# A change to a kernel

A Trainium2 kernel in raw Bass. Each change is traced through the code before it is run; then its result is given, and at the end why.

## The inputs

From the reference program:

~~~python
kernel_name = 'mk_seq_preln_d1_jaxref_r4_5ae320'
_drawn_inputs = setup_inputs
def setup_inputs(seed: int=0):
    np.random.seed(seed)
    _w = jnp.asarray
    def _L0_attn_setup():
        import jax, jax.numpy as jnp
        import numpy as np
        B, N, DIM, H, DH = (1, 512, 256, 16, 64)
        EPS = 0.001
        def _split_heads(t):
            b, n, _ = t.shape
            return t.reshape(b, n, H, DH).transpose(0, 2, 1, 3)
        key = jax.random.key(seed)
        ks = jax.random.split(key, 6)
        x = jax.random.normal(ks[0], (B, N, DIM), dtype=jnp.float32)
        scale = 1.0 / np.sqrt(DIM)
        Wq = jax.random.normal(ks[1], (DIM, H * DH), dtype=jnp.float32) * scale
        Wk = jax.random.normal(ks[2], (DIM, H * DH), dtype=jnp.float32) * scale
        Wv = jax.random.normal(ks[3], (DIM, H * DH), dtype=jnp.float32) * scale
        Wo = jax.random.normal(ks[4], (H * DH, DIM), dtype=jnp.float32) * (1.0 / np.sqrt(H * DH))
        bo = jax.random.normal(ks[5], (DIM,), dtype=jnp.float32) * 0.01
        return {'x': x, 'Wq': Wq, 'Wk': Wk, 'Wv': Wv, 'Wo': Wo, 'bo': bo}
    _L0_attn_in = _L0_attn_setup()
    def _L0_ffn_setup():
        import jax, jax.numpy as jnp
        import numpy as np
        BLOCK = 16
        _GRID = jnp.array([0.0, 0.5, 1.0, 1.5, 2.0, 3.0, 4.0, 6.0], dtype=jnp.float32)
        _MID = jnp.array([0.25, 0.75, 1.25, 1.75, 2.5, 3.5, 5.0], dtype=jnp.float32)
        def fp4_quant_dequant(x):
            shape = x.shape
            xb = x.reshape(shape[:-1] + (shape[-1] // BLOCK, BLOCK))
            scale = jnp.max(jnp.abs(xb), axis=-1, keepdims=True) / 6.0
            scale = jnp.maximum(scale, jnp.float32(1e-12))
            xn = xb / scale
            idx = jnp.searchsorted(_MID, jnp.abs(xn))
            q = _GRID[idx] * jnp.sign(xn) * scale
            return q.reshape(shape)
        def fp4_linear(x, w):
            xq = fp4_quant_dequant(x)
            wq = fp4_quant_dequant(w)
            return jnp.einsum('bsk,nk->bsn', xq, wq)
        key = jax.random.key(seed)
        k1, k2, k3, k4 = jax.random.split(key, 4)
        H, I = (256, 704)
        x = jax.random.normal(k1, (4, 1024, H), dtype=jnp.float32)
        w_gate = jax.random.normal(k2, (I, H), dtype=jnp.float32) * 0.02
        w_up = jax.random.normal(k3, (I, H), dtype=jnp.float32) * 0.02
        w_down = jax.random.normal(k4, (H, I), dtype=jnp.float32) * 0.02
        return {'x': x, 'w_gate': w_gate, 'w_up': w_up, 'w_down': w_down}
    _L0_ffn_in = _L0_ffn_setup()
    _d = {'L0_attn_x': _L0_attn_in['x'], 'L0_attn_Wq': _L0_attn_in['Wq'], 'L0_attn_Wk': _L0_attn_in['Wk'], 'L0_attn_Wv': _L0_attn_in['Wv'], 'L0_attn_Wo': _L0_attn_in['Wo'], 'L0_attn_bo': _L0_attn_in['bo'], 'L0_ffn_w_gate': _L0_ffn_in['w_gate'], 'L0_ffn_w_up': _L0_ffn_in['w_up'], 'L0_ffn_w_down': _L0_ffn_in['w_down']}
    _x0 = _d['L0_attn_x']
    _d['L0_attn_x'] = jax.random.normal(jax.random.fold_in(jax.random.key(seed), 1), (16, 512, 256), dtype=_x0.dtype)
    del _x0
    return _d
def setup_inputs(seed=0):
    import zlib
    import numpy as np
    out = dict(_drawn_inputs(seed))
    spreads = {}
    factors = {'L0_attn_bo': 5.269}
    for name, (base, spread) in spreads.items():
        noise = np.random.default_rng([zlib.crc32(name.encode()), seed]).standard_normal(out[name].shape)
        drawn = base * np.exp(spread * noise) if base else spread * noise
        out[name] = jnp.asarray(drawn.astype(out[name].dtype))
    for name, factor in factors.items():
        out[name] = (out[name] * factor).astype(out[name].dtype)
    return out
~~~

## The kernel

This version passes the check below. Parts that the changes do not touch are left out, as marked.

~~~python
from contextlib import ExitStack
import concourse.bass as bass
from concourse import mybir
ALU = mybir.AluOpType
ACT = mybir.ActivationFunctionType
AX = mybir.AxisListType
F32 = mybir.dt.float32
F32R = mybir.dt.float32r
I32 = mybir.dt.int32
BF16 = mybir.dt.bfloat16
P = 128
HALF = 2
# ... lines 13 to 19 left out
class Banks:
    def __init__(self, table):
        self.table = table
        self.last = {}
    def take(self, pe, key, seq, sem, value):
        k = self.table[key]
        if k in self.last:
            was, count, at = self.last[k]
            pe.wait_ge(was, count(at))
        self.last[k] = (sem, value, seq)
        return k
def in_turn(keys, banks):
    return {key: n % banks for n, key in enumerate(keys)}
def build_program(nc, x, Wq, Wk, Wv, Wo, bo, w_gate, w_up, w_down, out):
    SEQS, N, DIM = x.shape
    INNER = Wq.shape[1]
    FFN = w_gate.shape[0]
    DH = 64
    HEADS = INNER // DH
    PAIRS = HEADS // 2
    CHUNKS = N // P
    UNITS = CHUNKS // HALF
    ALL_CHUNKS = SEQS * CHUNKS
    ALL_HALVES = SEQS * UNITS
    KD = DIM // P
# ... lines 45 to 47 left out
    FH = FFN // 2
    VW = DH + 1
    XB, HB = DIM // FP4_BLOCK, FFN // FP4_BLOCK
    HALF_PAIRS = PAIRS // 2
# ... lines 52 to 56 left out
    with ExitStack() as ctx:
        def sb(name, shape, dt=F32):
            return ctx.enter_context(nc.sbuf_tensor(name, shape, dt))
        def sem(name):
            return ctx.enter_context(nc.semaphore(name))
        def sems(name, n):
            return [sem(f"{name}{k}") for k in range(n)]
        wqk_hi, wqk_lo = sb("wqk_hi", [P, KD, 2 * INNER], F32R), sb("wqk_lo", [P, KD, 2 * INNER], F32R)
        wv_hi, wv_lo = sb("wv_hi", [P, KD, INNER], F32R), sb("wv_lo", [P, KD, INNER], F32R)
        wo_hi, wo_lo = sb("wo_hi", [P, KI, DIM], F32R), sb("wo_lo", [P, KI, DIM], F32R)
        wg_hi, wg_lo = sb("wg_hi", [P, KD, FFN], F32R), sb("wg_lo", [P, KD, FFN], F32R)
# ... lines 68 to 74 stand in the diff
        x_bias = [sb(f"x_bias{k}", [P, HALF, DIM]) for k in range(2)]
        stats1 = sb("stats1", [P, HALF, 6])
        mv1 = sb("mv1", [P, HALF, 2])
        var1 = sb("var1", [P, HALF])
# ... lines 79 to 89 stand in the diff
        attnT_hi, attnT_lo = sb("attnT_hi", [P, KI, P], F32R), sb("attnT_lo", [P, KI, P], F32R)
        x2 = sb("x2", [P, CHUNKS, DIM])
# ... lines 92 to 99 left out
        xqT_hi, xqT_lo = sb("xqT_hi", [P, KD, P], F32R), sb("xqT_lo", [P, KD, P], F32R)
# ... lines 101 to 107 left out
        hqT_hi, hqT_lo = sb("hqT_hi", [P, KF, P], F32R), sb("hqT_lo", [P, KF, P], F32R)
        out_sb = sb("out_sb", [P, 2, DIM])
# ... lines 110 to 116 stand in the diff
        ffn_w_loaded = sems("ffn_w_loaded", 3)
        ffn_w_step = sem("ffn_w_step")
# ... lines 119 to 125 stand in the diff
            sem("ln1_stats"), sem("ln1_mean"), sem("ln1_var"), sem("ln1_rstd"), sem("ln1_shift"), sem("xn_ready"))
        x_bias_ready = sem("x_bias_ready")
        xT_turned, xT_hi_ready, xT_ready = sem("xT_turned"), sem("xT_hi_ready"), sem("xT_ready")
        qk_projected, qk_relu, qk_ready = sem("qk_projected"), sem("qk_relu"), sem("qk_ready")
        v_projected, v_ready = sem("v_projected"), sem("v_ready")
        scores_done, probs_ready = sem("scores_done"), sem("probs_ready")
        k_turned, k_ready = sem("k_turned"), sem("k_ready")
        av_done, den_ready, attn_ready = sem("av_done"), sem("den_ready"), sem("attn_ready")
        kv_done, state_ready = sem("kv_done"), sem("state_ready")
        attn_turned, attnT_hi_ready, attnT_ready = sem("attn_turned"), sem("attnT_hi_ready"), sem("attnT_ready")
        wo_done, x2_ready = sem("wo_done"), sem("x2_ready")
        ln2_stats, ln2_mean, ln2_var, ln2_rstd, ln2_shift, xn2_ready = (
            sem("ln2_stats"), sem("ln2_mean"), sem("ln2_var"), sem("ln2_rstd"), sem("ln2_shift"), sem("xn2_ready"))
        x_amax_ready, x_scale_ready, x_inv_ready, x_scaled_ready = (
            sem("x_amax_ready"), sem("x_scale_ready"), sem("x_inv_ready"), sem("x_scaled_ready"))
        x_square_ready, x_round, x_grid_ready, xq_ready = (
            sem("x_square_ready"), sem("x_round"), sem("x_grid_ready"), sem("xq_ready"))
        xq_turned, xqT_hi_ready, xqT_ready = sem("xq_turned"), sem("xqT_hi_ready"), sem("xqT_ready")
        gate_done, up_done = sem("gate_done"), sem("up_done")
        silu_ready, hid_ready = sem("silu_ready"), sem("hid_ready")
        h_amax_ready, h_scale_ready, h_inv_ready, h_scaled_ready = (
            sem("h_amax_ready"), sem("h_scale_ready"), sem("h_inv_ready"), sem("h_scaled_ready"))
        h_square_ready, h_round, h_grid_ready, hq_ready = (
            sem("h_square_ready"), sem("h_round"), sem("h_grid_ready"), sem("hq_ready"))
        hq_turned, hqT_hi_ready, hqT_ready = sem("hq_turned"), sem("hqT_hi_ready"), sem("hqT_ready")
        down_done, out_ready = sem("down_done"), sem("out_ready")
        out_stored = sems("out_stored", 2)
# ... lines 153 to 158 left out
        def run_steps(step):
# ... lines 160 to 162 left out
            for c in range(3):
                step(SEQS, c)
        keys = []
        for c in range(CHUNKS):
            odd, update = c % 2 == 1, c < CHUNKS - 1
            keys += [("x", c, 0)] * (not odd) + [("scores", c, n) for n in range(4)]
# ... lines 169 to 171 left out
            for n in range(2):
                keys += [("qk", c, 2 * n), ("qk", c, 2 * n + 1)] * odd + [("hq", c, n)]
# ... lines 174 to 180 stand in the diff
        for key in keys:
            if key[0] in ("av", "kv") and key[2] % 2 == 0 and len(spread) % 8 == 7:
                spread.append(("none", len(spread), 0))
# ... lines 184 to 191 stand in the diff
        JOBS_AT = {(0, "attend"): (0,), (0, "update"): (1,), (0, "end"): (2,), (1, "scores"): (3,),
                   (1, "project"): (4,), (1, "end"): (5,), (2, "scores"): (6,), (2, "attend"): (7,)}
# ... lines 194 to 201 left out
        def ffn_turns(job):
# ... lines 203 to 209 left out
            lo, hi = 2 * j * P, min((2 * j + 2) * P, FFN)
            return [
                ([(r * DIM + kt * P, kt * 2 + r) for kt in range(KD) for r in range(2)],
                 (wg_hi, wg_lo) if which == "gate" else (wu_hi, wu_lo),
                 (slice(0, KD), slice(lo, hi)),
                 lambda t, n=hi - lo: t[:].rearrange("p (k r) n -> p k (r n)", k=KD)[:, :, 0:n])
            ]
        def as_rows(t, k):
            return t.rearrange("p (k n) -> p k n", k=k)
# ... lines 219 to 225 stand in the diff
            (as_rows(flat_slots(x2[:]), 4), wo_hi[:, 4:8, :], wo_lo[:, 4:8, :]),
        ]
        block = ctx.enter_context(nc.Block())
        @block.sync
        def _(sp):
# ... lines 231 to 235 left out
            load_x(0, 0)
            wq_rows = Wq.rearrange("(k p) n -> p k n", p=P)
# ... lines 238 to 244 stand in the diff
                which, j, _ = ffn_jobs[n]
                stage, loaded = w_stage[n % 3], ffn_w_loaded[n % 3]
# ... lines 247 to 252 left out
                pair = stage[:, 0:2 * DIM].rearrange("p (r k) -> p r k", r=2)
                if (2 * j + 2) * P <= FFN:
                    sp.dma_start(pair, w[2 * j * P:(2 * j + 2) * P, :].rearrange("(r p) k -> p r k", p=P)
                                 ).then_inc(loaded, 16)
                else:
                    sp.wait_ge(cleared, 1)
# ... lines 259 to 268 stand in the diff
                         ).then_inc(bias_loaded, 16)
            for n in range(1, len(ffn_jobs)):
                load_ffn_weight(n)
            def step(b, c):
                g, u = CHUNKS * b + c, UNITS * b + c // 2
# ... lines 274 to 282 left out
        def _(pe):
            banks = Banks(bank_of)
            def product(dst, lhs_at, rhs_at, k_tiles, first=False, last=False):
                for kt in range(k_tiles):
                    at = pe.matmul(dst, lhs_at(kt), rhs_at(kt), start=first and kt == 0,
                                   stop=last and kt == k_tiles - 1)
# ... lines 289 to 341 stand in the diff
                for n in range(2):
                    k = banks.take(pe, ("k", c, n), b, k_ready, lambda b, n=n: 2 * ((CHUNKS - 1) * b + c) + n + 1)
                    for j in range(4):
                        last = pe.transpose(turn[k][:, j, :], qkT[:, PAIRS + 4 * n + j, t * P:(t + 1) * P], ident[:])
                    last.then_inc(k_turned, 1)
            def attend(b, c, g, u):
                pe.wait_ge(v_ready, 4 * (u + 1))
                if c:
                    pe.wait_ge(state_ready, (CHUNKS - 1) * b + c)
                v = v1[c // 2]
# ... lines 352 to 379 stand in the diff
                for n in range(2):
                    k = banks.take(pe, ("kv", c, n), b, state_ready, lambda b: (CHUNKS - 1) * b + c + 1)
                    for j in range(HALF_PAIRS):
                        pair = HALF_PAIRS * n + j
                        for odd in range(2):
                            last = pe.matmul(bank[k][DH * odd:DH * odd + DH, j * VW:(j + 1) * VW],
                                             k_tok[:, pair * P + DH * odd:pair * P + DH * odd + DH],
                                             v[:, c % 2, 2 * pair + odd, :],
                                             start=j == 0, stop=True, skip_group_check=True)
                last.then_inc(kv_done, 1)
            def turn_attn(b, c, g, n):
# ... lines 391 to 397 stand in the diff
                dst = bank[k][:, 0:DIM]
                pe.wait_ge(attnT_hi_ready, 2 * (g + 1))
                product(dst, lambda kt: attnT_hi[:, kt, :], lambda kt: wo_hi[:, kt, :], KI, first=True)
                product(dst, lambda kt: attnT_hi[:, kt, :], lambda kt: wo_lo[:, kt, :], KI)
                pe.wait_ge(attnT_ready, 2 * (g + 1))
                product(dst, lambda kt: attnT_lo[:, kt, :], lambda kt: wo_hi[:, kt, :], KI, last=True
# ... lines 404 to 410 left out
            def gate_up(b, c, g, half):
                cols = slice(half * FH, (half + 1) * FH)
                pe.wait_ge(xqT_hi_ready, g + 1)
                for s, (w_hi, w_lo, done, used) in enumerate(((wg_hi, wg_lo, gate_done, silu_ready),
# ... lines 415 to 417 left out
                    dst = bank[k][:, 0:FH]
# ... lines 419 to 423 left out
            def turn_hq(b, c, g, n):
# ... lines 425 to 427 left out
                for kt in range(k0, k1):
                    last = pe.transpose(turn[k][:, kt - k0, :], hq[:, kt * P:(kt + 1) * P], ident[:])
                last.then_inc(hq_turned, 1)
            def down(b, c, g):
                k = banks.take(pe, ("down", c, 0), b, out_ready, lambda b: CHUNKS * b + c - 2)
                dst = bank[k][:, 0:DIM]
                pe.wait_ge(hqT_hi_ready, 2 * (g + 1))
                product(dst, lambda kt: hqT_hi[:, kt, :], lambda kt: wd_hi[:, kt, :], KF, first=True)
                product(dst, lambda kt: hqT_hi[:, kt, :], lambda kt: wd_lo[:, kt, :], KF)
# ... lines 437 to 448 stand in the diff
                    pe.wait_ge(ffn_w_quantized, job + 1)
                    for m, (blocks, *_) in enumerate(ffn_turns(ffn_jobs[job])):
                        m += first_turn_of(job)
                        k = banks.take(pe, W_BANKS[m], 0, ffn_w_ready, lambda b, m=m: m + 1)
                        for col, place in blocks:
                            last = pe.transpose(turn[k][:, place, :], hq[:, col:col + P], ident[:])
                        last.then_inc(ffn_w_turned, 1)
            def step(b, c):
                g, u = CHUNKS * b + c, UNITS * b + c // 2
# ... lines 458 to 504 left out
                if now:
                    if g == 0:
                        pe.wait_ge(wo_w_ready, 2)
# ... lines 508 to 511 left out
        def _(act):
            def flat(t):
                return t.rearrange("p j t -> p (j t)")
            def evacuate_v(c, u, t, par, first=0):
                for n in range(2):
                    act.wait_ge(v_projected, 4 * u + 2 * t + n + 1)
                    act.activation(v1[par][:, t, n * 8:n * 8 + 8, 0:DH],
                                   bank[bank_of["v", c, first + n]][:].rearrange("p (h e) -> p h e", e=DH),
                                   ACT.Copy).then_inc(v_ready, 1)
            def relu_qk(c, u, n):
                m = QK_ORDER[n]
                act.wait_ge(qk_projected, PAIRS * u + n + 1)
                act.activation(flat(qkT[:, 2 * m:2 * m + 2, :]), bank[bank_of["qk", c, n]][:], ACT.Relu
# ... lines 525 to 531 stand in the diff
                act.activation(hi, src, ACT.Copy).then_inc(attn_w_hi, 1)
            def high_ffn_weights(jobs):
                for job in jobs:
                    for m, (_, (hi, _), (rows, cols), part) in enumerate(ffn_turns(ffn_jobs[job])):
                        m += first_turn_of(job)
                        act.wait_ge(ffn_w_turned, m + 1)
                        act.activation(hi[:, rows, cols], part(turn[bank_of[W_BANKS[m]]]),
                                       ACT.Copy).then_inc(ffn_w_hi, 1)
            def normalize_x(u, par):
                act.wait_ge(ln1_shift, u + 1)
                for t in range(HALF):
# ... lines 543 to 545 left out
            def square_weights(job):
                act.wait_ge(ffn_w_step, 4 * job + 4)
                cols = ffn_jobs[job][2]
                act.activation(w_square[:, job % 2, 0:cols], w_stage[job % 3][:, 0:cols], ACT.Square,
# ... lines 550 to 556 stand in the diff
            normalize_x(1, 1)
            for n in range(3):
                relu_qk("first", 0, n)
            square_weights(0)
            for n in range(3, 5):
                relu_qk("first", 0, n)
            square_weights(1)
            for n in range(5, 7):
                relu_qk("first", 0, n)
            square_weights(2)
            relu_qk("first", 0, 7)
            def tail(b, c):
                g = CHUNKS * b + c
                def high_xq():
                    act.wait_ge(xq_turned, g - 1)
                    act.activation(flat(xqT_hi[:]), flat(turn[bank_of["xq", c, 0]][:, 0:KD, :]),
                                   ACT.Copy).then_inc(xqT_hi_ready, 1)
# ... lines 574 to 578 left out
                def high_hq(n):
                    k0, k1 = HQ_GROUPS[n]
                    act.wait_ge(hq_turned, 2 * (g - 3) + n + 1)
                    act.activation(flat(hqT_hi[:, k0:k1, :]), flat(turn[bank_of["hq", c, n]][:, 0:k1 - k0, :]),
                                   ACT.Copy).then_inc(hqT_hi_ready, 1)
# ... lines 584 to 610 left out
            def step(b, c):
# ... lines 612 to 620 left out
                def high_attn(n):
                    act.wait_ge(attn_turned, 2 * g + n + 1)
                    act.activation(flat(attnT_hi[:, 4 * n:4 * n + 4, :]), flat(turn[bank_of["attn", c, n]][:]),
                                   ACT.Copy).then_inc(attnT_hi_ready, 1)
                def high_hq(n):
                    k0, k1 = HQ_GROUPS[n]
                    act.wait_ge(hq_turned, 2 * (g - 3) + n + 1)
                    act.activation(flat(hqT_hi[:, k0:k1, :]), flat(turn[bank_of["hq", c, n]][:, 0:k1 - k0, :]),
                                   ACT.Copy).then_inc(hqT_hi_ready, 1)
                def high_xq():
                    act.wait_ge(xq_turned, g - 1)
                    act.activation(flat(xqT_hi[:]), flat(turn[bank_of["xq", c, 0]][:, 0:KD, :]),
                                   ACT.Copy).then_inc(xqT_hi_ready, 1)
# ... lines 634 to 643 left out
                if now and c < CHUNKS - 1:
                    for n in range(2):
                        act.wait_ge(k_turned, 2 * ((CHUNKS - 1) * b + c) + n + 1)
                        act.activation(k_tok[:, n * 512:(n + 1) * 512], flat(turn[bank_of["k", c, n]][:]),
                                       ACT.Copy).then_inc(k_ready, 1)
# ... lines 649 to 691 left out
                    normalize_x(u + 2, c // 2)
                high_ffn_weights(jobs_at(g, "end"))
# ... lines 694 to 708 stand in the diff
                pool.wait_ge(ln1_rstd, u + 1)
                pool.tensor_tensor(shift1[:], minus_mean1[:], rstd1[:], ALU.mult).then_inc(ln1_shift, 1)
            def add_bias(u, par):
# ... lines 712 to 714 left out
                pool.tensor_tensor(x_bias[par][:], x_in[par][:],
                                   bias_row[:].rearrange("p (a d) -> p a d", a=1).broadcast_to([P, HALF, DIM]),
# ... lines 717 to 725 left out
            def scale_weights(jobs):
                for job in jobs:
                    cols = ffn_jobs[job][2]
# ... lines 729 to 734 left out
            def add_eps(u, n):
                at = qkT[:, 2 * QK_ORDER[n]:2 * QK_ORDER[n] + 2, :].rearrange("p j t -> p (j t)")
                pool.wait_ge(qk_relu, PAIRS * u + n + 1)
                pool.tensor_scalar(at, at, QK_EPS, 1.0, ALU.add, ALU.mult).then_inc(qk_ready, 1)
# ... lines 739 to 747 left out
            def step(b, c):
# ... lines 749 to 792 left out
        def _(dve):
            def flat(t):
                return t.rearrange("p j t -> p (j t)")
# ... lines 796 to 799 left out
            def low(dst, src, hi, sem, value, done):
                dve.wait_ge(sem, value)
                dve.tensor_tensor(dst, src, hi.bitcast(F32), ALU.subtract).then_inc(done, 1)
            def ln1_begin(u, par):
# ... lines 804 to 806 left out
                for t in range(HALF):
                    last = dve.bn_stats(stats1[:, t, :], x_in[par][:, t, :])
                last.then_inc(ln1_stats, 1)
            def ln1_var_of(u):
                for t in range(HALF):
                    last = dve.bn_aggr(mv1[:, t, :], stats1[:, t, :])
                last.then_inc(ln1_mean, 1)
                dve.wait_ge(ln1_mean, u + 1)
# ... lines 815 to 821 stand in the diff
                                  ).then_inc(amax_ready, 1)
                dve.wait_ge(amax_ready, g + 1)
# ... lines 824 to 826 left out
            def round_scale(scaled, src, inv, n, inv_ready, scaled_ready, g):
                dve.wait_ge(inv_ready, g + 1)
                dve.scalar_tensor_tensor(blocks(scaled), blocks(src), -TIE_DOWN, each(inv, n, FP4_BLOCK), ALU.mult,
# ... lines 830 to 837 left out
            dve.memset(state[:], 0.0)
            for k in range(2):
                last = dve.memset(v1[k][:, :, :, DH:VW], 1.0)
            last = dve.memset(w_stage[2][:, DIM:2 * DIM], 0.0)
            last.then_inc(cleared, 1)
# ... lines 843 to 856 stand in the diff
                tile = w_stage[job % 3][:, 0:cols]
                amax, scale, inv = h_amax[:, 0:nb], w_scales[job % 4][:, 0:nb], h_inv[:, 0:nb]
                at = 4 * job
# ... lines 860 to 864 left out
                dve.wait_ge(ffn_w_step, at + 1)
# ... lines 866 to 868 left out
                dve.wait_ge(ffn_w_step, at + 2)
                dve.reciprocal(inv, scale).then_inc(ffn_w_step, 1)
                dve.wait_ge(ffn_w_step, at + 3)
                dve.scalar_tensor_tensor(blocks(tile), blocks(tile), -TIE_DOWN, each(inv, nb, FP4_BLOCK), ALU.mult,
                                         ALU.mult).then_inc(ffn_w_step, 1)
            def quantize_end(job):
                cols = ffn_jobs[job][2]
# ... lines 876 to 881 left out
            def low_ffn_weights(jobs):
                for job in jobs:
                    for m, (_, (hi, lo), (rows, cols), part) in enumerate(ffn_turns(ffn_jobs[job])):
                        m += first_turn_of(job)
                        low(lo[:, rows, cols], part(turn[bank_of[W_BANKS[m]]]), hi[:, rows, cols],
                            ffn_w_hi, m + 1, ffn_w_ready)
# ... lines 888 to 896 stand in the diff
            quantize_begin(2)
            quantize_end(1)
            quantize_end(2)
            def step(b, c):
                g, u = CHUNKS * b + c, UNITS * b + c // 2
# ... lines 902 to 904 left out
                def is_step(n):
# ... lines 906 to 914 stand in the diff
                        flat(attnT_hi[:, 4 * n:4 * n + 4, :]), attnT_hi_ready, 2 * g + n + 1, attnT_ready)
                def low_hq(n):
                    k0, k1 = HQ_GROUPS[n]
                    low(flat(hqT_lo[:, k0:k1, :]), flat(turn[bank_of["hq", c, n]][:, 0:k1 - k0, :]),
                        flat(hqT_hi[:, k0:k1, :]), hqT_hi_ready, 2 * (g - 3) + n + 1, hqT_ready)
                def add_state():
                    got = side_by_side("kv", c, 0)
                    held = state[:].rearrange("p (n j) e -> p n (j e)", n=2)
                    dve.wait_ge(kv_done, (CHUNKS - 1) * b + c + 1)
                    if c == 0:
                        dve.tensor_copy(held, got).then_inc(state_ready, 1)
                    else:
                        dve.tensor_tensor(held, held, got, ALU.add).then_inc(state_ready, 1)
                def round_h(n):
                    round_end(h_scaled[:], h_square[:], h_square_ready, h_round, h_grid_ready, n)
                def normalize(half):
# ... lines 931 to 937 stand in the diff
                                      ALU.mult).then_inc(attn_ready, 1)
# ... lines 939 to 941 left out
                def low_xq():
                    low(flat(xqT_lo[:]), flat(turn[bank_of["xq", c, 0]][:, 0:KD, :]), flat(xqT_hi[:]),
# ... lines 944 to 965 left out
                def residual():
# ... lines 967 to 969 left out
                    dve.tensor_tensor(out_sb[:, c % 2, :], bank[bank_of["down", c, 0]][:, 0:DIM],
                                      x2[:, (c - 3) % CHUNKS, :], ALU.add).then_inc(out_ready, 1)
# ... lines 972 to 1098 left out
~~~

## The check

Each version is built for the chip and then run in the instruction-level simulator with its race detector on. The run must end, and the outputs must be finite and agree with the reference within bounds. A version can fail by a data race, a semaphore race, a deadlock, NaN or inf, wrong values, a read of memory that it has not written, or a refusal by the build. The simulator fills memory that was never written with NaN and refuses most reads of bytes that still belong to an earlier tile.

## Change 1, to the kernel above

~~~diff
--- before.py
+++ after.py
@@ -68,7 +68,8 @@
         wu_hi, wu_lo = sb("wu_hi", [P, KD, FFN], F32R), sb("wu_lo", [P, KD, FFN], F32R)
         wd_hi, wd_lo = sb("wd_hi", [P, KF, DIM], F32R), sb("wd_lo", [P, KF, DIM], F32R)
         ident = sb("ident", [P, P])
-        causal = sb("causal", [P, P])
+        ident_swapped = sb("ident_swapped", [P, P])
+        causal = sb("causal", [P, 3 * DH])
         bias_row = sb("bias_row", [P, DIM])
         minus_half = sb("minus_half", [P, HALF])
         x_in = [sb(f"x_in{k}", [P, HALF, DIM]) for k in range(2)]
@@ -79,11 +80,11 @@
         rstd1, shift1 = sb("rstd1", [P, HALF]), sb("shift1", [P, HALF])
         minus_mean1, minus_mean2 = sb("minus_mean1", [P, HALF]), sb("minus_mean2", [P, 1])
         xn = sb("xn", [P, HALF, DIM])
-        xT_hi, xT_lo = sb("xT_hi", [P, KD, HALF * P], F32R), sb("xT_lo", [P, KD, HALF * P], F32R)
+        xT_hi, xT_lo = sb("xT_hi", [P, KD, HALF, 3 * DH], F32R), sb("xT_lo", [P, KD, HALF, 3 * DH], F32R)
         qkT = sb("qkT", [P, 2 * PAIRS, HALF * P])
         v1 = [sb(f"v1_{k}", [P, HALF, HEADS, VW]) for k in range(2)]
         k_tok = sb("k_tok", [P, INNER])
-        probs = sb("probs", [P, HEADS, P])
+        probs_banks = sb("probs", [P, 4, 6 * DH])
         state = sb("state", [P, PAIRS, VW])
         inv_den = sb("inv_den", [P, HEADS])
         attn = sb("attn", [P, INNER])
@@ -110,7 +111,7 @@
         banks_all = ctx.enter_context(nc.psum_tensor("bank", [P, 8, 512], F32))
         bank = [banks_all[:, k, :] for k in range(8)]
         turn = [t.rearrange("p (j t) -> p j t", t=P) for t in bank]
-        attn_w_loaded = sems("attn_w_loaded", 5)
+        attn_w_loaded = sems("attn_w_loaded", 6)
         wv_hi_ready, attn_w_hi, attn_w_ready, wo_w_ready = (
             sem("wv_hi_ready"), sem("attn_w_hi"), sem("attn_w_ready"), sem("wo_w_ready"))
         bias_loaded = sem("bias_loaded")
@@ -119,7 +120,7 @@
         ffn_w_square, ffn_w_grid = sem("ffn_w_square"), sem("ffn_w_grid")
         ffn_w_quantized = sem("ffn_w_quantized")
         ffn_w_turned, ffn_w_hi, ffn_w_ready = sem("ffn_w_turned"), sem("ffn_w_hi"), sem("ffn_w_ready")
-        zeroed, constants_ready = sem("zeroed"), sem("constants_ready")
+        zeroed, masked, constants_ready = sem("zeroed"), sem("masked"), sem("constants_ready")
         cleared = sem("cleared")
         x_loaded = sems("x_loaded", 2)
         ln1_stats, ln1_mean, ln1_var, ln1_rstd, ln1_shift, xn_ready = (
@@ -174,7 +175,7 @@
             for n in range(2):
                 keys += [("gate_up", c, 2 * n), ("gate_up", c, 2 * n + 1), ("attn", c, n)]
             keys += [("qk", c, n) for n in range(4, PAIRS) if odd] + [("down", c, 0), ("wo", c, 0)]
-        QK_ORDER = [0, 4, 1, 5, 2, 6, 3, 7]
+        QK_ORDER = [0, 4, 2, 6, 1, 5, 3, 7]
         first = [("x", "first", 0)] + [("v", "first", n) for n in range(2 * HALF)]
         first += [("qk", "first", n) for n in range(PAIRS)]
         spread = []
@@ -184,8 +185,23 @@
             spread.append(key)
         spread += [("none", len(spread) + k, 0) for k in range(-len(spread) % 8)]
         bank_of = {**in_turn(first, 8), **in_turn(spread, 8)}
-        def probs_slot(head):
-            return (head // 8 * 2 + head % 2) * 4 + head % 8 // 2
+        def key_rows(pair, late):
+            at = DH * ((pair >= PAIRS // 2) != late)
+            return slice(at, at + DH)
+        def query_rows(pair, late):
+            at = DH * ((pair % 2 == 1) != late)
+            return slice(at, at + DH)
+        def early_cols(pair):
+            at = pair % 2 * 3 * DH
+            return slice(at, at + DH)
+        def late_cols(pair):
+            at = pair % 2 * 3 * DH + (1 + pair // (PAIRS // 2)) * DH
+            return slice(at, at + DH)
+        def key_order(pair):
+            return slice(DH, 3 * DH) if pair >= PAIRS // 2 else slice(0, P)
+        def key_cols(t, pair, late):
+            at = t * P + DH * ((pair >= PAIRS // 2) != late)
+            return slice(at, at + DH)
         ffn_jobs = [(which, j, 2 * DIM) for which in ("gate", "up") for j in range(KF // 2)]
         GATE_UP_JOBS = len(ffn_jobs)
         ffn_jobs += [("down", r, FFN) for r in range(KD)]
@@ -219,7 +235,8 @@
         def flat_slots(t):
             return t.rearrange("p a t -> p (a t)")
         attn_weights = [
-            (as_rows(flat_slots(probs[:]), KD), wv_hi[:], wv_lo[:]),
+            (flat_slots(probs_banks[:])[:, 0:INNER], wv_hi[:, 0, :], wv_lo[:, 0, :]),
+            (k_tok[:], wv_hi[:, 1, :], wv_lo[:, 1, :]),
             (as_rows(flat_slots(qkT[:, 0:PAIRS, :]), KD), wqk_hi[:, :, 0:INNER], wqk_lo[:, :, 0:INNER]),
             (as_rows(flat_slots(qkT[:, PAIRS:2 * PAIRS, :]), KD), wqk_hi[:, :, INNER:], wqk_lo[:, :, INNER:]),
             (as_rows(attn[:], 4), wo_hi[:, 0:4, :], wo_lo[:, 0:4, :]),
@@ -238,7 +255,7 @@
             wk_rows = Wk.rearrange("(k p) n -> p k n", p=P)
             wv_rows = Wv.rearrange("(k p) n -> p k n", p=P)
             wo_rows = Wo.rearrange("(k p) n -> p k n", p=P)
-            rows = [wv_rows, wq_rows, wk_rows, wo_rows[:, 0:4, :], wo_rows[:, 4:8, :]]
+            rows = [wv_rows[:, 0, :], wv_rows[:, 1, :], wq_rows, wk_rows, wo_rows[:, 0:4, :], wo_rows[:, 4:8, :]]
             def load_attn_weight(n):
                 sp.dma_start(attn_weights[n][0], rows[n]).then_inc(attn_w_loaded[n], 16)
             def load_ffn_weight(n):
@@ -259,10 +276,10 @@
                     rest = FFN - (2 * j + 1) * P
                     sp.dma_start(pair[:, 0, :], w[2 * j * P:(2 * j + 1) * P, :]).then_inc(loaded, 16)
                     sp.dma_start(pair[0:rest, 1, :], w[(2 * j + 1) * P:FFN, :]).then_inc(loaded, 16)
-            for n in range(3):
+            for n in range(4):
                 load_attn_weight(n)
             load_x(1, 1)
-            for n in range(3, 5):
+            for n in range(4, 6):
                 load_attn_weight(n)
             load_ffn_weight(0)
             sp.dma_start(bias_row[:], bo.rearrange("(a d) -> a d", a=1).broadcast_to([P, DIM])
@@ -289,53 +306,63 @@
                 return at
             def turn_x(b, c, u):
                 pe.wait_ge(xn_ready, u + 1)
-                k = banks.take(pe, ("x", c, 0), b, xT_ready, lambda b: (UNITS * b + c // 2 + 2) if c != "first" else 1)
+                k = banks.take(pe, ("x", c, 0), b, xT_ready, lambda b: 2 * (UNITS * b + c // 2 + 1) + 1 if c != "first" else 1)
                 for kt in range(KD):
                     for t in range(HALF):
                         last = pe.transpose(turn[k][:, kt * HALF + t, :], xn[:, t, kt * P:(kt + 1) * P], ident[:])
                 last.then_inc(xT_turned, 1)
             def project_v(b, c, u, t, first=0):
-                at = slice(t * P, (t + 1) * P)
-                pe.wait_ge(xT_hi_ready, u + 1)
                 for n in range(2):
+                    pe.wait_ge(xT_hi_ready, 2 * u + n + 1)
                     cols = slice(n * 512, (n + 1) * 512)
                     k = banks.take(pe, ("v", c, first + n), b, v_ready,
                                    lambda b, n=n: 4 * (UNITS * b + c // 2 + 1) + 2 * t + n + 1 if c != "first"
                                    else 2 * t + n + 1)
                     dst = bank[k][:]
-                    product(dst, lambda kt: xT_hi[:, kt, at], lambda kt: wv_hi[:, kt, cols], KD, first=True)
+                    at = key_order(n * PAIRS // 2)
+                    product(dst, lambda kt: xT_hi[:, kt, t, at], lambda kt: wv_hi[:, kt, cols], KD, first=True)
                     if c == "first" and not t:
-                        pe.wait_ge(attn_w_ready, 1)
-                    product(dst, lambda kt: xT_hi[:, kt, at], lambda kt: wv_lo[:, kt, cols], KD)
-                    if not n:
-                        pe.wait_ge(xT_ready, u + 1)
-                    product(dst, lambda kt: xT_lo[:, kt, at], lambda kt: wv_hi[:, kt, cols], KD, last=True
+                        pe.wait_ge(attn_w_ready, 2)
+                    product(dst, lambda kt: xT_hi[:, kt, t, at], lambda kt: wv_lo[:, kt, cols], KD)
+                    pe.wait_ge(xT_ready, 2 * u + n + 1)
+                    product(dst, lambda kt: xT_lo[:, kt, t, at], lambda kt: wv_hi[:, kt, cols], KD, last=True
                             ).then_inc(v_projected, 1)
             def project_qk(b, c, u, n0, n1):
-                pe.wait_ge(xT_ready, u + 1)
+                pe.wait_ge(xT_ready, 2 * u + 2)
                 for n in range(n0, n1):
                     k = banks.take(pe, ("qk", c, n), b, qk_relu,
                                    lambda b, n=n: PAIRS * (UNITS * b + c // 2 + 1) + n + 1 if c != "first" else n + 1)
                     for s in range(2):
                         at = slice((2 * QK_ORDER[n] + s) * P, (2 * QK_ORDER[n] + s + 1) * P)
                         dst = bank[k][:, s * HALF * P:(s + 1) * HALF * P]
-                        product(dst, lambda kt: wqk_hi[:, kt, at], lambda kt: xT_hi[:, kt, :], KD, first=True)
-                        product(dst, lambda kt: wqk_lo[:, kt, at], lambda kt: xT_hi[:, kt, :], KD)
-                        last = product(dst, lambda kt: wqk_hi[:, kt, at], lambda kt: xT_lo[:, kt, :], KD, last=True)
+                        to = key_order(max(2 * QK_ORDER[n] + s - PAIRS, 0))
+                        product(dst, lambda kt: wqk_hi[:, kt, at], lambda kt: xT_hi[:, kt, :, to], KD, first=True)
+                        product(dst, lambda kt: wqk_lo[:, kt, at], lambda kt: xT_hi[:, kt, :, to], KD)
+                        last = product(dst, lambda kt: wqk_hi[:, kt, at], lambda kt: xT_lo[:, kt, :, to], KD, last=True)
                     last.then_inc(qk_projected, 1)
             def scores(b, c, g, u):
                 t = c % 2
-                for n in range(HEADS // 8):
+                for n in range(2):
                     pe.wait_ge(qk_ready, PAIRS * u + 4 * (n + 1))
                     to = [banks.take(pe, ("scores", c, 2 * n + odd), b, probs_ready,
                                         lambda b, m=2 * n + odd: 4 * (CHUNKS * b + c) + m + 1) for odd in range(2)]
-                    for k in range(4):
-                        for odd in range(2):
-                            rows = slice(DH * odd, DH * odd + DH)
-                            pair = 4 * n + k
-                            last = pe.matmul(bank[to[odd]][:, k * P:(k + 1) * P],
-                                             qkT[rows, PAIRS + pair, t * P:(t + 1) * P],
-                                             qkT[rows, pair, t * P:(t + 1) * P], start=True, stop=True)
+                    for j in (2 * n, 2 * n + 1):
+                        for pair in (j, j + PAIRS // 2):
+                            step = 1 + pair // (PAIRS // 2)
+                            cols = slice(j % 2 * 3, j % 2 * 3 + 1 + step, step)
+                            for odd in range(2):
+                                rows = slice(DH * odd, DH * odd + DH)
+                                dst = bank[to[odd]][key_rows(pair, False), 0:6 * DH].rearrange(
+                                    "p (a t) -> p a t", t=DH)[:, cols, :]
+                                pe.matmul(dst, qkT[rows, PAIRS + pair, key_cols(t, pair, False)],
+                                          qkT[rows, pair, t * P:(t + 1) * P].rearrange("p (a t) -> p a t", t=DH),
+                                          start=True, stop=True)
+                        for pair in (j + PAIRS // 2, j):
+                            for odd in range(2):
+                                rows = slice(DH * odd, DH * odd + DH)
+                                last = pe.matmul(bank[to[odd]][key_rows(pair, True), late_cols(pair)],
+                                                 qkT[rows, PAIRS + pair, key_cols(t, pair, True)],
+                                                 qkT[rows, pair, t * P + DH:(t + 1) * P], start=True, stop=True)
                     last.then_inc(scores_done, 2)
             def turn_k(b, c):
                 t = c % 2
@@ -352,28 +379,37 @@
                 to = [[banks.take(pe, ("av", c, 2 * half + odd), b, attn_ready,
                                   lambda b, half=half: 2 * (CHUNKS * b + c) + half + 1) for odd in range(2)]
                       for half in range(2)]
+                def dst(pair, odd, late):
+                    j = pair % HALF_PAIRS
+                    return bank[to[pair // HALF_PAIRS][odd]][query_rows(pair, late), j * VW:(j + 1) * VW]
                 if c:
-                    for half in range(2):
+                    for half in (1, 0):
                         for j in range(HALF_PAIRS):
                             pair = HALF_PAIRS * half + j
                             for odd in range(2):
                                 rows = slice(DH * odd, DH * odd + DH)
-                                for th in range(2):
-                                    at = c % 2 * P + th * DH
-                                    pe.matmul(bank[to[half][odd]][th * DH:th * DH + DH, j * VW:(j + 1) * VW],
-                                              qkT[rows, pair, at:at + DH], state[rows, pair, :],
+                                for late in (False, True):
+                                    at = c % 2 * P + late * DH
+                                    pe.matmul(dst(pair, odd, late), qkT[rows, pair, at:at + DH], state[rows, pair, :],
                                               start=j == 0, stop=False, skip_group_check=True)
-                for half in range(2):
-                    pe.wait_ge(probs_ready, 4 * g + 2 * half + 2)
-                    for j in range(HALF_PAIRS):
-                        for odd in range(2):
-                            head = 2 * (HALF_PAIRS * half + j) + odd
-                            for th in range(2):
-                                last = pe.matmul(bank[to[half][odd]][th * DH:th * DH + DH, j * VW:(j + 1) * VW],
-                                                 probs[:, probs_slot(head), th * DH:th * DH + DH],
-                                                 v[:, c % 2, head, :],
-                                                 start=not c and j == 0, stop=True, skip_group_check=True)
-                    last.then_inc(av_done, 1)
+                for j in range(HALF_PAIRS):
+                    if j % 2 == 0:
+                        pe.wait_ge(probs_ready, 4 * g + j + 2)
+                    for odd in range(2):
+                        for pair in (j, j + HALF_PAIRS):
+                            rows = key_rows(pair, False)
+                            for late, cols in ((False, early_cols(pair)), (True, late_cols(pair))):
+                                pe.matmul(dst(pair, odd, late), probs_banks[rows, 2 * (j // 2) + odd, cols],
+                                          v[rows, c % 2, 2 * pair + odd, :],
+                                          start=not c and j == 0, stop=False, skip_group_check=True)
+                for j in range(0, HALF_PAIRS, 2):
+                    for odd in range(2):
+                        for pair in (j, j + HALF_PAIRS, j + 1, j + 1 + HALF_PAIRS):
+                            rows = key_rows(pair, True)
+                            last = pe.matmul(dst(pair, odd, True), probs_banks[rows, j + odd, late_cols(pair)],
+                                             v[rows, c % 2, 2 * pair + odd, :],
+                                             start=False, stop=True, skip_group_check=True)
+                last.then_inc(av_done, 1)
             def update_state(b, c):
                 pe.wait_ge(k_ready, 2 * ((CHUNKS - 1) * b + c + 1))
                 v = v1[c // 2]
@@ -391,7 +427,8 @@
                 pe.wait_ge(attn_ready, 2 * (g + 1))
                 k = banks.take(pe, ("attn", c, n), b, attnT_ready, lambda b: 2 * (CHUNKS * b + c) + n + 1)
                 for j in range(4):
-                    last = pe.transpose(turn[k][:, j, :], attn[:, (4 * n + j) * P:(4 * n + j + 1) * P], ident[:])
+                    last = pe.transpose(turn[k][:, j, :], attn[:, (4 * n + j) * P:(4 * n + j + 1) * P],
+                                        ident_swapped[:] if j % 2 else ident[:])
                 last.then_inc(attn_turned, 1)
             def project_out(b, c, g):
                 k = banks.take(pe, ("wo", c, 0), b, x2_ready, lambda b: CHUNKS * b + c + 1)
@@ -437,12 +474,12 @@
                 pe.wait_ge(hqT_ready, 2 * (g + 1))
                 product(dst, lambda kt: hqT_lo[:, kt, :], lambda kt: wd_hi[:, kt, :], KF, last=True
                         ).then_inc(down_done, 1)
-            pe.wait_ge(constants_ready, 3)
+            pe.wait_ge(constants_ready, 6)
             turn_x(0, "first", 0)
-            pe.wait_ge(wv_hi_ready, 1)
+            pe.wait_ge(wv_hi_ready, 2)
             for t in range(HALF):
                 project_v(0, "first", 0, t, 2 * t)
-            pe.wait_ge(attn_w_ready, 3)
+            pe.wait_ge(attn_w_ready, 4)
             project_qk(0, "first", 0, 0, PAIRS)
             def turn_weights(jobs):
                 for job in jobs:
@@ -525,7 +562,10 @@
                                ).then_inc(qk_relu, 1)
             def high_x(c, u):
                 act.wait_ge(xT_turned, u + 1)
-                act.activation(flat(xT_hi[:]), flat(turn[bank_of["x", c, 0]][:]), ACT.Copy).then_inc(xT_hi_ready, 1)
+                to, got = xT_hi[:].rearrange("p k h t -> p (k h) t"), turn[bank_of["x", c, 0]]
+                act.activation(to[:, :, 0:P], got[:], ACT.Copy).then_inc(xT_hi_ready, 1)
+                act.wait_ge(xT_hi_ready, 2 * u + 1)
+                act.activation(to[:, :, P:3 * DH], to[:, :, 0:DH].bitcast(F32), ACT.Copy).then_inc(xT_hi_ready, 1)
             def high_weight(n):
                 src, hi, _ = attn_weights[n]
                 act.wait_ge(attn_w_loaded[n], 16)
@@ -550,7 +590,7 @@
                                scale=SQUARE_SCALE).then_inc(ffn_w_square, 1)
             normalize_x(0, 0)
             high_x("first", 0)
-            for n in range(1, 5):
+            for n in range(2, 6):
                 high_weight(n)
             for t in range(HALF):
                 evacuate_v("first", 0, t, 0, 2 * t)
@@ -694,15 +734,31 @@
             run_steps(step)
         @block.gpsimd
         def _(pool):
+            early, late_0, late_4 = (causal[:, k * DH:(k + 1) * DH] for k in range(3))
             pool.memset(ident[:], 0.0).then_inc(zeroed, 1)
             pool.memset(causal[:], 1.0).then_inc(zeroed, 1)
+            pool.memset(ident_swapped[:], 0.0).then_inc(zeroed, 1)
             pool.memset(minus_half[:], -0.5).then_inc(constants_ready, 1)
-            pool.wait_ge(zeroed, 2)
+            pool.wait_ge(zeroed, 3)
             pool.affine_select(out=ident[:], in_=ident[:], compare_op=ALU.not_equal, fill=1.0, base=0,
                                pattern=[[-1, P]], channel_multiplier=1).then_inc(constants_ready, 1)
-            pool.affine_select(out=causal[:], in_=causal[:], compare_op=ALU.is_ge, fill=0.0, base=0,
-                               pattern=[[1, P]], channel_multiplier=-1).then_inc(constants_ready, 1)
-            pool.wait_ge(constants_ready, 3)
+            pool.affine_select(out=late_0, in_=late_0, compare_op=ALU.is_ge, fill=0.0, base=DH,
+                               pattern=[[1, DH]], channel_multiplier=-1).then_inc(constants_ready, 1)
+            pool.affine_select(out=late_4, in_=late_4, compare_op=ALU.is_ge, fill=0.0, base=0,
+                               pattern=[[1, DH]], channel_multiplier=-1).then_inc(masked, 1)
+            pool.wait_ge(masked, 1)
+            pool.affine_select(out=late_4, in_=late_4, compare_op=ALU.is_ge, fill=1.0, base=DH - 1,
+                               pattern=[[0, DH]], channel_multiplier=-1).then_inc(masked, 1)
+            pool.wait_ge(masked, 2)
+            pool.affine_select(out=early, in_=late_4, compare_op=ALU.is_ge, fill=0.0, base=DH,
+                               pattern=[[1, DH]], channel_multiplier=-1).then_inc(constants_ready, 1)
+            pool.affine_select(out=ident_swapped[:, 0:DH], in_=ident_swapped[:, 0:DH], compare_op=ALU.not_equal,
+                               fill=1.0, base=-DH, pattern=[[-1, DH]], channel_multiplier=1
+                               ).then_inc(constants_ready, 1)
+            pool.affine_select(out=ident_swapped[:, DH:P], in_=ident_swapped[:, DH:P], compare_op=ALU.not_equal,
+                               fill=1.0, base=0, pattern=[[-1, DH]], channel_multiplier=1
+                               ).then_inc(constants_ready, 1)
+            pool.wait_ge(constants_ready, 6)
             def rstd_1(u):
                 pool.wait_ge(ln1_var, u + 1)
                 pool.tensor_tensor(rstd1[:], var1[:], minus_half[:], ALU.pow).then_inc(ln1_rstd, 1)
@@ -815,7 +871,11 @@
                 dve.tensor_scalar(minus_mean1[:], mv1[:, :, 0], -1.0, None, ALU.mult)
                 dve.tensor_scalar(var1[:], mv1[:, :, 1], LN_EPS, None, ALU.add).then_inc(ln1_var, 1)
             def low_x(c, u):
-                low(flat(xT_lo[:]), flat(turn[bank_of["x", c, 0]][:]), flat(xT_hi[:]), xT_hi_ready, u + 1, xT_ready)
+                hi, lo = (t[:].rearrange("p k h t -> p (k h) t") for t in (xT_hi, xT_lo))
+                got = turn[bank_of["x", c, 0]]
+                low(lo[:, :, 0:P], got[:], hi[:, :, 0:P], xT_hi_ready, 2 * u + 1, xT_ready)
+                dve.wait_ge(xT_ready, 2 * u + 1)
+                dve.tensor_copy(lo[:, :, P:3 * DH], lo[:, :, 0:DH].bitcast(F32)).then_inc(xT_ready, 1)
             def round_begin(amax, scale, inv, src, sem, value, amax_ready, scale_ready, inv_ready, g):
                 dve.wait_ge(sem, value)
                 dve.tensor_reduce(amax, blocks(src), AX.X, ALU.max, apply_absolute_value=True
@@ -843,14 +903,17 @@
             ln1_begin(0, 0)
             dve.wait_ge(ln1_stats, 1)
             ln1_var_of(0)
-            src, hi, lo = attn_weights[0]
-            dve.wait_ge(attn_w_loaded[0], 16)
-            dve.tensor_copy(hi, src).then_inc(wv_hi_ready, 1)
-            low(lo, src, hi, wv_hi_ready, 1, attn_w_ready)
+            for n in (0, 1):
+                src, hi, lo = attn_weights[n]
+                dve.wait_ge(attn_w_loaded[n], 16)
+                dve.tensor_copy(hi, src).then_inc(wv_hi_ready, 1)
+            for n in (0, 1):
+                src, hi, lo = attn_weights[n]
+                low(lo, src, hi, wv_hi_ready, n + 1, attn_w_ready)
             low_x("first", 0)
-            for n in (1, 2):
+            for n in (2, 3):
                 src, hi, lo = attn_weights[n]
-                low(lo, src, hi, attn_w_hi, n, attn_w_ready)
+                low(lo, src, hi, attn_w_hi, n - 1, attn_w_ready)
             def quantize_begin(job):
                 cols = ffn_jobs[job][2]
                 nb = cols // FP4_BLOCK
@@ -888,9 +951,9 @@
             ln1_begin(1, 1)
             dve.wait_ge(ln1_stats, 2)
             ln1_var_of(1)
-            for n in (3, 4):
+            for n in (4, 5):
                 src, hi, lo = attn_weights[n]
-                low(lo, src, hi, attn_w_hi, n, wo_w_ready)
+                low(lo, src, hi, attn_w_hi, n - 1, wo_w_ready)
             quantize_begin(0)
             quantize_begin(1)
             quantize_end(0)
@@ -906,9 +969,9 @@
                     return g == n
                 def mask(n):
                     dve.wait_ge(scores_done, 4 * g + 2 * (n // 2) + 2)
-                    dve.tensor_tensor(probs[:, 4 * n:4 * n + 4, :],
-                                      bank[bank_of["scores", c, n]][:].rearrange("p (h t) -> p h t", t=P),
-                                      causal[:].rearrange("p (a t) -> p a t", a=1).broadcast_to([P, 4, P]),
+                    dve.tensor_tensor(probs_banks[:, n, :].rearrange("p (a t) -> p a t", a=2),
+                                      bank[bank_of["scores", c, n]][:, 0:6 * DH].rearrange("p (a t) -> p a t", a=2),
+                                      causal[:].rearrange("p (a t) -> p a t", a=1).broadcast_to([P, 2, 3 * DH]),
                                       ALU.mult).then_inc(probs_ready, 1)
                 def low_attn(n):
                     low(flat(attnT_lo[:, 4 * n:4 * n + 4, :]), flat(turn[bank_of["attn", c, n]][:]),
@@ -931,7 +994,7 @@
                     got = side_by_side("av", c, 2 * half).rearrange("p o (j e) -> p o j e", e=VW)
                     inv = inv_den[:, 8 * half:8 * half + 8].rearrange("p (o j a) -> p o j a", o=2, a=1)
                     to = attn[:, half * 512:(half + 1) * 512].rearrange("p (j o e) -> p o j e", o=2, e=DH)
-                    dve.wait_ge(av_done, 2 * g + half + 1)
+                    dve.wait_ge(av_done, g + 1)
                     dve.reciprocal(inv, got[:, :, :, DH:VW]).then_inc(den_ready, 1)
                     dve.wait_ge(den_ready, 2 * g + half + 1)
                     dve.tensor_tensor(to, got[:, :, :, 0:DH], inv.broadcast_to([P, 2, HALF_PAIRS, DH]),
~~~

### Trace

1. Hunks in order.
 - Buffers: `ident_swapped` new, `causal` 128 to 192 columns, `xT_hi/lo` 256 to 384 per kt, probs 2048 to 1536 floats.
 - Semaphores: `attn_w_loaded` 5 to 6, `masked` new.
 - `QK_ORDER` reordered; `probs_slot` replaced by row and column helpers.
 - Weight staging: Wv split over the probs buffer and `k_tok`; loads renumbered.
 - PE: `turn_x` bank value, `project_v`, `project_qk`, `scores`, `attend`, swapped transposes in `turn_attn`, start-up waits.
 - ACT: two-part `high_x`, weights 2 to 5.
 - Pool: masks and `ident_swapped`.
 - DVE: two-part `low_x`, weight indices, `mask`, `av_done` value.

2. Space. Growth is 512 + 256 + 2048 − 2048 = 768 bytes per partition. Several buffer lines are left out, so the total cannot be formed; nothing printed shows an overflow.

3. Weight staging. `flat_slots(probs_banks[:])[:, 0:INNER]` takes 1024 of 1536 floats, and `k_tok` has 1024. DVE copies n = 0, 1 and raises `wv_hi_ready` to 2; the lows wait 1 and 2 and raise `attn_w_ready` to 2. ACT handles n = 2..5, so `attn_w_hi` is 1..4, and the lows wait `n - 1` = 1, 2, then 3, 4. PE waits `wv_hi_ready` 2, `attn_w_ready` 2 before using wv_lo, and 4 before Q/K. Could ACT write `k_tok` while Wv is still staged there? It waits on `k_turned`, which PE raises after its `attn_w_ready` 4, so those reads are over.

4. Constants. `zeroed` gets three increments and Pool waits for 3. `constants_ready` gets minus_half, ident, late_0, early and two swapped halves: 6, the value awaited. `late_4` is edited in place behind `masked` 1, and `early` reads it behind `masked` 2. Its last write is thus covered by the 6.
 Values: late_0 keeps p ≤ 64 + x. late_4 keeps p ≤ x on rows 0..63 and is 1 below, since 63 − p < 0 there. early keeps the triangle above, and p − 64 ≤ x below. In `ident_swapped`, column c < 64 has its one at p = c + 64, and column 64 + c at p = c. This is the half-swap permutation.

5. xT. `turn[k]` is [P, 4, 128] with slot kt*2+t, matching "p (k h) t". ACT writes columns 0:128, waits `2 * u + 1`, then copies 0:64 to 128:192; DVE does the same for lo. Outputs are F32R tiles, inputs are bitcast to F32. For u = 0, `project_v` n = 0 waits hi 1 and lo 1 and reads 0:128; n = 1 waits 2 and 2 and reads 64:192. For u = 5 the waits are 11 and 12. All bytes are written before the read.
 Does `project_qk` have hi's copied part? It waits only `xT_ready` 2u+2, which implies hi 2u+1. At start-up `project_v` has already waited for hi 2. In the steps the call order is left out; the PE queue holds the stronger wait if V precedes Q/K. The printed lines show no reverse order.
 Bank release: unit U releases at 2U + 1, after DVE's only PSUM read; the second DVE operation reads SBUF. For "first" that is 1. Correct.

6. Token order of K and V. `key_order` gives tokens 0..127 for pairs 0..3, and 64..127 then 0..63 for pairs 4..7. V columns n = 1 are heads 8..15, pairs 4..7, with the same order. In `project_qk`, Q chunks give max(.., 0) = 0 and K chunk 8 + pair gives pair. `update_state` contracts `k_tok` with v per pair, both permuted alike, so the sum is unchanged. The moving operand is [P, 2, 128] against a [P, 256] output: 256 elements each, within one bank.

7. Scores readiness. Order 0, 4, 2, 6 covers chunks 0, 1, 8, 9, 4, 5, 12, 13: Q and K of pairs 0, 1, 4, 5. Scores n = 0 uses j = 0, 1, pairs 0, 4, 1, 5, waiting 8u + 4. n = 1 uses 2, 6, 3, 7 at 8u + 8. The wait and the order agree.

8. Scores coverage, j = 0. Pair 0 early: step 1, slots 0 and 1, rows 0:64. Pair 4: slice(0, 3, 2), slots 0 and 2, rows 64:128, keys at t*P + 64, its early tokens. Late: pair 4 rows 0:64 slot 2, pair 0 rows 64:128 slot 1. For j = 1: slots 3, 4 and 3, 5. Every element of columns 0:384 is written before `mask` reads it. Each is written once with start=True, so cleared bits lose nothing. Bank `to[odd]` always gets row tile DH*odd, so row tiles do not mix. `scores_done` grows 4 per chunk, as `mask` awaits. `mask` multiplies slots [early, late_0, late_4] twice; the order fits.

9. Attend. `probs_banks` index 2*(j//2)+odd is the bank just masked; j = 0 waits 4g+2 and j = 2 waits 4g+4. Early keys feed both query halves, late keys only the late half; the skipped block is the causal zero. Operand rows of probs and v match in both.
 Flags: c = 0, j = 0 starts both column halves of all four banks. Odd pairs use other columns with bits clear, so they overwrite; the late pass accumulates. For c > 0 the state matmuls start instead. `stop` is never set on early query blocks, but `skip_group_check=True` stands there, and the PSUM page of the Trainium skill says last_mm has no observable effect.

10. Do different row tiles write one bank × quadrant concurrently? The Trainium skill's PSUM page warns that this collides. State writes to[0][1] on rows 64, and pair 0 odd 1 writes it from rows 0. Between them stand two pair-4 matmuls on row tile 64, which cannot share that tile with the state matmul. The TensorE page states that MATMULs start and end in program order, so the state write precedes. For to[1][0], state half 1 comes 16 matmuls earlier, which is what `(1, 0)` arranges. From early to late, to[0][0] is last written by pair 3 odd 0 on rows 0; its late write on rows 64 follows pair 3 odd 1 on rows 0 and pair 7 odd 1. The occupied tile separates these as well. to[1][1] is last written on rows 64 by pair 7 odd 1; its late write from rows 0 follows late matmuls of pairs 0 and 1 on rows 64. Separated again. A checker that knows no queue order might object; no printed line shows one.

11. `av_done` now rises once per chunk, on the last matmul, which ends last; both `normalize` halves wait g + 1. Denominators share the rows of their numerators. Odd pairs sit half-swapped in `attn`, and j odd equals pair odd because 4n is even, so `ident_swapped` restores order by in.T @ permutation. Probs are overwritten at g + 1 only after later scores, behind attend on PE.

12. Weighing: no counter, index or permutation is wrong. The riskiest accesses are the mixed row tiles in the av banks, closed by in-order matmuls with an occupied tile between, and the transpose through a permutation. Remaining doubts are the unformed space total and the builder's shape rules. The forecast is a pass.

Verdict before the run: it passes the check (chance of passing: 81 in 100).

### Result

The version failed with a data race.

~~~text
PsumBankConflict: PSUM bank conflict (core 0): PE WRITE(bank) and the earlier PE WRITE(bank) both use PSUM bank 2, partitions 64-95, and nothing orders them: the earlier instruction is PE instruction #205 and engine PE is only synchronized with PE instructions through #164. PSUM collision: two Tensor Engine matmuls from different row tiles (stationary operands at SBUF partitions 0 and 64, tiling mode 64x64) write the same PSUM bank quadrant (partitions 64-127 and 64-127) without ordering. The PE array runs different row tiles of one tiling mode concurrently; on trn2 this is NRT error 1004 (PSUM_COLLISION) at 4 or more fp32 columns per matmul and silently wrong sums at 1-2 columns.
Prior Instruction I-547 :  PE Matmult out=[dt.float32@bank_set+263363:[[4096, 64], [1, 65]]] in=[dt.float32@v1_0_set+390:[[2080, 64], [1, 65]], dt.float32@probs_set+960:[[1536, 64], [1, 64]]] start_tensor_calc=False stop_tensor_calc=False tile_size=(64, 64) tile_position=(0, 64) 
Current Instruction I-555 :  PE Matmult out=[dt.float32@bank_set+263168:[[4096, 64], [1, 65]]] in=[dt.float32@v1_0_set+133120:[[2080, 64], [1, 65]], dt.float32@probs_set+98368:[[1536, 64], [1, 64]]] start_tensor_calc=False stop_tensor_calc=True tile_size=(64, 64) tile_position=(64, 64) 
~~~

## Trying a fix

The prior write is pair 3, odd 0, early keys: v1 offset 390 = 6 × 65 is head 6 on rows 0. The current write is pair 0, odd 0, late keys: v1 offset 133120 = 64 × 2080 is head 0 on rows 64. Both reach `to[0][0]`, bank 2, partitions 64 to 127, at columns 195 and 0. The new late loop swaps row tiles in each av bank without a wait. Step 10 saw this pair but took queue order and an occupied tile for ordering; neither is a completion wait. For `c` > 0 the same slip stands between the state and early passes: `to[0][1]` goes from rows 64 to 0, `to[1][0]` from 0 to 64. Each pass uses one row tile per bank, so a completion wait at both pass boundaries suffices and keeps the skipped causal block.

~~~diff
--- before.py
+++ after.py
@@ -133,4 +133,5 @@
         k_turned, k_ready = sem("k_turned"), sem("k_ready")
         av_done, den_ready, attn_ready = sem("av_done"), sem("den_ready"), sem("attn_ready")
+        av_pass = sem("av_pass")
         kv_done, state_ready = sem("kv_done"), sem("state_ready")
         attn_turned, attnT_hi_ready, attnT_ready = sem("attn_turned"), sem("attnT_hi_ready"), sem("attnT_ready")
@@ -391,6 +392,9 @@
                                 for late in (False, True):
                                     at = c % 2 * P + late * DH
-                                    pe.matmul(dst(pair, odd, late), qkT[rows, pair, at:at + DH], state[rows, pair, :],
-                                              start=j == 0, stop=False, skip_group_check=True)
+                                    last = pe.matmul(dst(pair, odd, late), qkT[rows, pair, at:at + DH],
+                                                     state[rows, pair, :],
+                                                     start=j == 0, stop=False, skip_group_check=True)
+                    last.then_inc(av_pass, 1)
+                    pe.wait_ge(av_pass, (2 * CHUNKS - 1) * b + 2 * c)
                 for j in range(HALF_PAIRS):
                     if j % 2 == 0:
@@ -400,7 +404,9 @@
                             rows = key_rows(pair, False)
                             for late, cols in ((False, early_cols(pair)), (True, late_cols(pair))):
-                                pe.matmul(dst(pair, odd, late), probs_banks[rows, 2 * (j // 2) + odd, cols],
-                                          v[rows, c % 2, 2 * pair + odd, :],
-                                          start=not c and j == 0, stop=False, skip_group_check=True)
+                                last = pe.matmul(dst(pair, odd, late), probs_banks[rows, 2 * (j // 2) + odd, cols],
+                                                 v[rows, c % 2, 2 * pair + odd, :],
+                                                 start=not c and j == 0, stop=False, skip_group_check=True)
+                last.then_inc(av_pass, 1)
+                pe.wait_ge(av_pass, (2 * CHUNKS - 1) * b + 2 * c + 1)
                 for j in range(0, HALF_PAIRS, 2):
                     for odd in range(2):
~~~

Each pass ends with an increment on its last matmul, and PE waits for it before the row tiles swap. With `CHUNKS` = 4, `av_pass` rises by 1 at c = 0 and by 2 at each later chunk: 7 per sequence. The waits ask for 7b + 2c after state and 7b + 2c + 1 after the early keys, which matches. The producer precedes its wait on one queue, so no deadlock arises. One semaphore is added. A later fault, hidden so far, is the main doubt. Chance of passing: 83 in 100.

The patched version passed the check.

The run confirms that the two waits on `av_pass` close both the reported conflict and whatever the later chunks would have raised; the patched version was not run on a chip. The counts of `av_pass` assume that `attend` is called once per chunk and in order; those calls stand in lines left out, and the passing run agrees with that. This is a cure, because real completion waits stand at both swaps. At the first swap `to[0][0]` and `to[1][1]` keep their row tile and wait too, so overlap there is given up. Neither wait was tested alone. The change's skipped causal block stays.

## Why change 1 failed

The deciding rule, from the message and the Trainium skill's PSUM page, is that two different row tiles of one tiling mode may not write one bank quadrant at once, and software must order them. Disjoint columns do not help.

In the kernel before the change, state products used rows `DH * odd` into `to[half][odd]`, one row tile per bank, and the probs products used all 128 rows.

The chip is unclear. The pages forbid overlap, but also say that matmuls start and end in program order; whether this spacing would collide stays open.

The trace in hindsight. Step 10 reached the very pair, "to[0][0] is last written by pair 3 odd 0 on rows 0; its late write on rows 64", then closed it with "The occupied tile separates these as well." It took program order of starts and ends as a substitute for synchronization. The message says that the array runs different row tiles of one tiling mode concurrently.

What had to be seen is that the printed code has no semaphore wait between the last early matmul and the first late one. The step's "no printed line shows one" set a checker aside, although the check names a race detector.

Its separations between the state and early products rest on the same argument. They were not reported, since chunk 0 failed first; the patched version puts a wait there too. Step 12 repeated the closure.

To carry over. When a change splits a contraction into row halves, list the stationary operand's start partition for each matmul into every bank quadrant; two different row tiles of one tiling mode there need a completion wait or an explicit drain between them, whatever matmuls of that mode stand in between.
